# A change to a kernel

A Trainium2 kernel in Tile for eight cores. Each change is traced through the code before it is run; then its result is given, and at the end why.

## The inputs

From the reference program:

~~~python
kernel_name = 'mk_sandwich_d1_jaxref_r4_3a0c24'
~~~

The reference program's inputs, by name, type and shape, before any split over the cores:

~~~text
L0_attn_x: bfloat16 [16, 1024, 256]
L0_attn_Wq: bfloat16 [256, 256]
L0_attn_Wk: bfloat16 [256, 256]
L0_attn_Wv: bfloat16 [256, 256]
L0_attn_Wo: bfloat16 [256, 256]
L0_attn_lambda_q1: bfloat16 [8]
L0_attn_lambda_k1: bfloat16 [8]
L0_attn_lambda_q2: bfloat16 [8]
L0_attn_lambda_k2: bfloat16 [8]
L0_attn_subln_g: bfloat16 [16]
L0_ffn_gate_w: bfloat16 [32, 256]
L0_ffn_gate_b: bfloat16 [32]
L0_ffn_w1: bfloat16 [32, 257, 1024]
L0_ffn_w2: bfloat16 [32, 1025, 256]
~~~

## The kernel

This version passes the check below.

~~~python
import math
import ml_dtypes
import numpy as np
import concourse.bass as bass
import concourse.tile as tile
from concourse import mybir
from concourse.kernels.custom_comms.mesh import tile_mesh_einops_device
from concourse.libnrt import PhysicalAddress
from concourse.replica_groups import get_dma_mask_from_physical, logical_to_physical_core_id
BF = mybir.dt.bfloat16
F32 = mybir.dt.float32
F16 = mybir.dt.float16
I16 = mybir.dt.int16
ACT = mybir.ActivationFunctionType
ALU = mybir.AluOpType
AX = mybir.AxisListType
GROUPS = [list(range(8))]
S = 1024
NT = 8
D = 256
LAMBDA_INIT = 0.8 - 0.6 * math.exp(-0.3 * 12)
EPS = 1e-5
SC = 128.0 * math.log2(math.e)
EXP_BIAS = float(round(127 * 128 - 128 * math.log2(1.5 * 1.0009)))
DVE_STEPS = (1, 6, 9, 14)
FREQ = np.array([1.0, 10.0, 100.0, float.fromhex("0x1.f40002p+9")], np.float32)
SAFE = 60.0
def input_shard_spec():
    ax = ("core_a", "core_b", "hbm")
    return {
        "L0_attn_x": (ax, None, None),
        "L0_ffn_w1": (ax, None, None),
        "L0_ffn_w2": (ax, None, None),
    }
def rope_tables():
    p = np.arange(128)
    col = np.arange(S)
    tok = (col % 128) * 8 + col // 128
    ang = (tok.astype(np.float32)[None, :] * FREQ[(p % 8) // 2][:, None]).astype(np.float32)
    ang = ang.astype(np.float64)
    return np.cos(ang).astype(np.float16), np.sin(ang).astype(np.float16)
def kernel(tc: tile.TileContext, ins: dict, outs: list) -> None:
    from contextlib import ExitStack
    with ExitStack() as ctx:
        _kernel(ctx, tc, ins, outs)
def _kernel(ctx, tc, ins, outs):
    nc = tc.nc
    V, A, G, PE = nc.vector, nc.scalar, nc.gpsimd, nc.tensor
    x_in = ins["L0_attn_x"]
    w1_in, w2_in = ins["L0_ffn_w1"], ins["L0_ffn_w2"]
    out = outs[0]
    const = ctx.enter_context(tc.sbuf_pool(name="const", bufs=1))
    pb = ctx.enter_context(tc.sbuf_pool(name="pb", bufs=2))
    pp = ctx.enter_context(tc.sbuf_pool(name="pp", bufs=11))
    wk = ctx.enter_context(tc.sbuf_pool(name="wk", bufs=2))
    ps_sc = ctx.enter_context(tc.psum_pool(name="ps_sc", bufs=3))
    ps_acc = ctx.enter_context(tc.psum_pool(name="ps_acc", bufs=1))
    ps_m = ctx.enter_context(tc.psum_pool(name="ps_m", bufs=1))
    def inline(arr, name):
        return nc.inline_tensor(np.ascontiguousarray(arr), name=name)
    xs = [pb.tile([128, NT, D], BF, name="xt") for _ in range(2)]
    xv = [x_in[b, :, :].rearrange("(p t) d -> p t d", p=128) for b in range(2)]
    for h in range(4):
        nc.sync.dma_start(out=xs[0][:, 2 * h : 2 * h + 2], in_=xv[0][:, 2 * h : 2 * h + 2])
    wq = {}
    ident = const.tile([128, 128], BF, name="ident")
    for nm in ("Wk", "Wq", "Wv", "Wo"):
        w = const.tile([128, 2, D], BF, name="w_" + nm)
        nc.scalar.dma_start(out=w[:], in_=ins["L0_attn_" + nm][:, :].rearrange("(k p) n -> p k n", p=128))
        wq[nm] = w
        if nm == "Wk":
            nc.scalar.dma_start(out=ident[:], in_=inline(np.eye(128).astype(ml_dtypes.bfloat16), "c_ident")[:, :])
    cos_np, sin_np = rope_tables()
    cosT = const.tile([128, S], F16, name="cosT")
    sinT = const.tile([128, S], F16, name="sinT")
    nc.sync.dma_start(out=cosT[:], in_=inline(cos_np, "c_cos")[:, :])
    nc.sync.dma_start(out=sinT[:], in_=inline(sin_np, "c_sin")[:, :])
    p_ = np.arange(128)
    misc_np = np.zeros((128, 8), np.float32)
    for j in range(4):
        misc_np[:, j] = np.where((p_ % 32) // 8 == j, SC / math.sqrt(8.0), 0.0)
    cmisc = const.tile([128, 8], F32, name="cmisc")
    nc.sync.dma_start(out=cmisc[:], in_=inline(misc_np, "c_misc")[:, :])
    oneh_np = np.zeros((4, 4, 32), np.float32)
    for a in range(4):
        oneh_np[a, a, :] = 1.0
    oneh = const.tile([4, 4, 32], BF, name="oneh")
    nc.sync.dma_start(out=oneh[:], in_=inline(oneh_np.astype(ml_dtypes.bfloat16), "c_oneh")[:, :, :])
    blk = const.tile([128, 16], BF, name="blk")
    blk_np = (p_[:, None] // 8 == np.arange(16)[None, :]).astype(ml_dtypes.bfloat16)
    nc.sync.dma_start(out=blk[:], in_=inline(blk_np, "c_blk")[:, :])
    mhalf = const.tile([128, 16], F32, name="mhalf")
    V.memset(mhalf[:], -0.5)
    lamv = const.tile([128, 4, 8], BF, name="lamv")
    for i, nm in enumerate(("lambda_q1", "lambda_k1", "lambda_q2", "lambda_k2")):
        nc.sync.dma_start(out=lamv[:, i, :], in_=ins["L0_attn_" + nm][:].partition_broadcast(128))
    gsub = const.tile([128, 1], BF, name="gsub")
    for r in range(8):
        nc.gpsimd.dma_start(out=gsub[16 * r : 16 * r + 16, :], in_=ins["L0_attn_subln_g"][:].unsqueeze(1))
    gw = const.tile([32, D], BF, name="gw")
    nc.sync.dma_start(out=gw[:], in_=ins["L0_ffn_gate_w"][:, :])
    gb = const.tile([32, 1], BF, name="gb")
    nc.sync.dma_start(out=gb[:], in_=ins["L0_ffn_gate_b"][:].unsqueeze(1))
    gbf = const.tile([32, 1], F32, name="gbf")
    V.tensor_copy(gbf[:], gb[:])
    w1s = const.tile([128, 4, 2, 1024], BF, name="w1s")
    w2s = const.tile([128, 4, 8, D], BF, name="w2s")
    b1s = const.tile([4, 1024], BF, name="b1s")
    b2s = const.tile([4, D], BF, name="b2s")
    def load_ffn(after):
        for a in range(4):
            V.tensor_copy(w1s[0:1, a, 0, 0:1], after)
            V.tensor_copy(w2s[0:1, a, 0, 0:1], after)
            nc.sync.dma_start(out=w1s[:, a], in_=w1_in[a, 0:256, :].rearrange("(k p) h -> p k h", p=128))
            nc.sync.dma_start(out=w2s[:, a], in_=w2_in[a, 0:1024, :].rearrange("(k p) h -> p k h", p=128))
        nc.sync.dma_start(out=b1s[:], in_=w1_in[:, 256, :])
        nc.sync.dma_start(out=b2s[:], in_=w2_in[:, 1024, :])
    wr = {}
    for nm in ("Wq", "Wk"):
        w = const.tile([128, 2, D], BF, name="wr_" + nm)
        V.tensor_scalar_mul(w[:, :, 0::2], wq[nm][:, :, 1::2], -1.0)
        V.tensor_copy(w[:, :, 1::2], wq[nm][:, :, 0::2])
        wr[nm] = w
    st_ = {"wide": True, "now": 0}
    def mt(shape, dtype, name):
        if st_["wide"]:
            return ps_sc.tile(shape, dtype, name=name, tag="sc")
        return ps_m.tile(shape, dtype, name=name, tag="m")
    late = {}
    def setup_late():
        gs = const.tile([128, 1], F32, name="gs")
        V.tensor_scalar_mul(gs[:], gsub[:], 1.0 - LAMBDA_INIT)
        wo = const.tile([128, 2, D], BF, name="wo")
        V.tensor_scalar_mul(wo[:], wq["Wo"][:], gs[:])
        lp = const.tile([128, 2, 8], F32, name="lp")
        V.tensor_tensor(lp[:], lamv[:, 0::2, :], lamv[:, 1::2, :], ALU.mult)
        ls = const.tile([128, 2], F32, name="ls")
        V.tensor_reduce(ls[:], lp[:], AX.X, ALU.add)
        le = const.tile([128, 2], F32, name="le")
        A.activation(le[:], ls[:], ACT.Exp)
        nlam = const.tile([128, 1], F32, name="nlam")
        V.tensor_tensor(nlam[:], le[:, 1:2], le[:, 0:1], ALU.subtract)
        V.tensor_scalar_add(nlam[:], nlam[:], -LAMBDA_INIT)
        gwT = const.tile([128, 2, 32], BF, name="gwT")
        gp = mt([128, 2, 32], BF, "gp")
        for k in range(2):
            PE.transpose(gp[:, k, :], gw[:, 128 * k : 128 * k + 128], ident[:32, :32])
        V.tensor_copy(gwT[:], gp[:])
        late.update(wo=wo, nlam=nlam, gwT=gwT)
    def rstd_of(mv, n):
        ve = wk.tile([128, NT], F32, name="ve", bufs=4)
        G.tensor_scalar(ve[:, :n], mv[:, :, 1], EPS, None, ALU.add)
        rs = wk.tile([128, NT], F32, name="rs", bufs=4)
        G.tensor_tensor(rs[:, :n], ve[:, :n], mhalf[:, :n], ALU.pow)
        return rs
    def ln_stats(src, n):
        mv = wk.tile([128, NT, 2], F32, name="mv", bufs=4)
        for t in range(n):
            st = wk.tile([128, 6], F32, name="st", bufs=4)
            V.bn_stats(st[:], src(t))
            V.bn_aggr(mv[:, t, :], st[:])
        return mv[:, :n, :], rstd_of(mv[:, :n, :], n)
    class Batch:
        pass
    HOLD, EVAC, WAIT = -1, -2, -3
    def par(*gens):
        live = [[g, 0] for g in gens]
        while live:
            if st_["wide"]:
                live.append(live.pop(0))
            it = next((it for it in live if it[1] <= st_["now"]), None)
            if it:
                try:
                    n = next(it[0]) or 1
                    while n < 0 and not st_["wide"]:
                        yield n
                        n = next(it[0]) or 1
                    it[1] = st_["now"] + max(n, 1) - 1
                except StopIteration:
                    live.remove(it)
                    continue
            yield
    def prep_ln(B, b):
        xt = xs[b]
        B.xn = pb.tile([128, NT, D], BF, name="xn", tag="xn", bufs=1)
        for h in range(4):
            mv, rs = ln_stats(lambda t: xt[:, 2 * h + t, :], 2)
            yield 2
            for t in range(2):
                eng = G if t and st_["wide"] else V
                eng.tensor_scalar(
                    B.xn[:, 2 * h + t, :], xt[:, 2 * h + t, :], mv[:, t, 0:1], rs[:, t : t + 1], ALU.subtract, ALU.mult
                )
            yield
    def load_x1():
        V.tensor_copy(xs[1][0:1, 0, 0:1], Bs[0].kT[0:1, 0, 0:1])
        nc.sync.dma_start(out=xs[1][:], in_=xv[1])
        yield 4
    def prep_xT(B):
        B.xT = pb.tile([128, 2, S], BF, name="xT", bufs=1)
        for t2 in range(4):
            tp = mt([128, 2, 2, 128], BF, "tp")
            for k in range(2):
                for t in range(2):
                    PE.transpose(tp[:, k, t, :], B.xn[:, 2 * t2 + t, 128 * k : 128 * k + 128], ident[:])
            yield EVAC
            V.tensor_copy(B.xT[:, :, 256 * t2 : 256 * t2 + 256], tp[:].rearrange("p k t c -> p k (t c)"))
            yield
    def prep_qk(B, c):
        if c == 0:
            B.kT = pb.tile([128, 2, S], BF, name="kT")
            B.qm = []
            B.big = pb.tile([128, 2, 2, 4], F32, name="big")
            G.memset(B.big[:], 0.0)
        wide = st_["wide"]
        qc = pb.tile([128, 4, S], BF, name="qm", bufs=4)
        B.qm.append(qc)
        n = 512 if wide else 256
        order = [(nm, h) for nm in ("Wk", "Wq") for h in range(S // n)]
        if wide:
            order = [("Wk", 0), ("Wq", 0), ("Wk", 1), ("Wq", 1)]
        add = V if wide else G
        for nm, h in order:
            sl = slice(n * h, n * h + n)
            ts = []
            pa = mt([128, 2, n], F32, "pa")
            for z, w in ((0, wq[nm]), (1, wr[nm])):
                for k in range(2):
                    PE.matmul(pa[:, z, :], w[:, k, 128 * c : 128 * c + 128], B.xT[:, k, sl], start=(k == 0), stop=(k == 1))
                if z == 0:
                    yield HOLD
            yield EVAC
            for z, tab in ((0, cosT), (1, sinT)):
                t1 = wk.tile([128, n], F32, name="t1", bufs=3)
                V.tensor_tensor(t1[:], pa[:, z, :], tab[:, sl], ALU.mult)
                ts.append(t1)
            if nm == "Wk":
                add.tensor_tensor(B.kT[:, c, sl], ts[0][:], ts[1][:], ALU.add)
            else:
                qT = wk.tile([128, n], BF, name="qT", bufs=2)
                yield
                V.tensor_tensor(qT[:], ts[0][:], ts[1][:], ALU.add)
                V.tensor_reduce(B.big[:, c, 1, h : h + 1], qT[:], AX.X, ALU.max, apply_absolute_value=True)
                for j in range(4):
                    V.tensor_scalar_mul(qc[:, j, sl], qT[:], cmisc[:, j : j + 1])
            yield
    def guard(B):
        for c in range(2):
            V.tensor_reduce(B.big[:, c, 0, 0:1], B.kT[:, c, :], AX.X, ALU.max, apply_absolute_value=True)
            yield
        red = wk.tile([128, 2, 2], F32, name="red", bufs=1)
        V.tensor_reduce(red[:], B.big[:], AX.X, ALU.max)
        pr = wk.tile([128, 2, 128], BF, name="pr", bufs=1)
        for c in range(2):
            V.tensor_tensor(
                pr[:, c, :],
                red[:, c, 0:1].broadcast_to([128, 128]),
                red[:, c, 1:2].broadcast_to([128, 128]),
                ALU.mult,
            )
        yield 2
        pg = mt([128, 2, 16], F32, "pg")
        for c in range(2):
            PE.matmul(pg[:, c, :], pr[:, c, :], blk[:], start=True, stop=True)
        yield EVAC
        mx = wk.tile([128, 1], F32, name="mx", bufs=1)
        V.tensor_reduce(mx[:], pg[:].rearrange("p c g -> p (c g)"), AX.X, ALU.max)
        V.tensor_scalar(mx[:], mx[:], SAFE * math.sqrt(8.0), None, ALU.is_le)
        B.unsafe = pb.tile([128, 1], mybir.dt.int32, name="unsafe")
        V.tensor_scalar(B.unsafe[:], mx[:], 0.5, None, ALU.is_lt)
        yield
    def fallback():
        for B, tag in zip(Bs, ("xn", "xT")):
            B.slow = pb.tile([128, NT, D], BF, name="slow" + tag, tag=tag, bufs=1)
            G.memset(B.slow[:], 0.0)
        either = wk.tile([1, 1], mybir.dt.int32, name="either", bufs=1)
        V.tensor_tensor(either[:], Bs[0].unsafe[0:1, :], Bs[1].unsafe[0:1, :], ALU.max)
        yield 4
        reg = nc.values_load(either[0:1, 0:1], min_val=0, max_val=1)
        yield 2
        with tc.If(reg > 0):
            for B in Bs:
                attention_with_max(B)
        yield
    def attention_with_max(B):
        with tc.For_i(0, 2, 1) as jj:
            with tc.For_i(0, NT, 1) as t:
                for c in range(2):
                    qd = wk.tile([128, 2, 128], BF, name="qd", bufs=1)
                    for jl in range(2):
                        V.tensor_copy(qd[:, jl : jl + 1, :], B.qm[c][:, bass.ds(2 * jj + jl, 1), bass.ds(128 * t, 128)])
                    for i in range(4):
                        vd = wk.tile([128, NT, 17], BF, name="vd", bufs=1)
                        V.tensor_copy(vd[:], B.va[:, :, bass.ds(17 * (8 * c + 2 * i) + 17 * jj, 17)])
                        oo = wk.tile([128, 2, 17], F32, name="oo", bufs=1)
                        for jl in range(2):
                            s = ps_sc.tile([128, 2, 512], F32, name="s", tag="sc")
                            for x in range(2):
                                PE.matmul(
                                    s[:, x, :],
                                    qd[32 * i : 32 * i + 32, jl, :],
                                    B.kT[32 * i : 32 * i + 32, c, 512 * x : 512 * x + 512],
                                    start=True,
                                    stop=True,
                                )
                            nm = wk.tile([128, 1], F32, name="nmx", bufs=1)
                            V.tensor_reduce(nm[:], s[:], AX.XY, ALU.max)
                            V.tensor_scalar_mul(nm[:], nm[:], -1.0 / SC)
                            Ps = wk.tile([128, 2, 512], I16, name="Ps", tag="ex_m", bufs=1)
                            A.activation(Ps[:].bitcast(BF), s[:], ACT.Exp, bias=nm[:], scale=1.0 / SC)
                            Pf = Ps[:].bitcast(BF).rearrange("p a b -> p (a b)")
                            tp = mt([128, NT, 128], BF, "tps")
                            for kt in range(NT):
                                PE.transpose(tp[:, kt, :], Pf[:, 128 * kt : 128 * kt + 128], ident[:])
                            PT = wk.tile([128, 2, 512], I16, name="PT", tag="ex_e", bufs=1)
                            Tf = PT[:].bitcast(BF).rearrange("p a b -> p (a b)")
                            V.tensor_copy(Tf, tp[:].rearrange("p k q -> p (k q)"))
                            po = ps_sc.tile([128, 17], F32, name="pos", tag="sc")
                            for kt in range(NT):
                                PE.matmul(po[:], Tf[:, 128 * kt : 128 * kt + 128], vd[:, kt, :], start=(kt == 0), stop=(kt == NT - 1))
                            V.tensor_copy(oo[:, jl, :], po[:])
                        rc = wk.tile([128, 2], F32, name="rcs", bufs=1)
                        V.reciprocal(rc[:].unsqueeze(2), oo[:, :, 16:17])
                        V.tensor_scalar_mul(rc[:, 1:2], rc[:, 1:2], late["nlam"][:])
                        for jl in range(2):
                            V.tensor_scalar_mul(oo[:, jl, 0:16], oo[:, jl, 0:16], rc[:, jl : jl + 1])
                        V.tensor_tensor(oo[:, 0, 0:16], oo[:, 0, 0:16], oo[:, 1, 0:16], ALU.add)
                        V.tensor_tensor(oo[:, 1, 0:16], oo[:, 0, 0:16], oo[:, 0, 0:16], ALU.mult)
                        ss = wk.tile([128, 1], F32, name="sss", bufs=1)
                        V.tensor_reduce(ss[:], oo[:, 1, 0:16], AX.X, ALU.add)
                        G.tensor_scalar(ss[:], ss[:], 1.0 / 16.0, EPS, ALU.mult, ALU.add)
                        G.tensor_tensor(ss[:], ss[:], mhalf[:, 0:1], ALU.pow)
                        V.tensor_scalar_mul(
                            B.slow[:, bass.ds(t, 1), bass.ds(16 * jj + 16 * (8 * c + 2 * i), 16)],
                            oo[:, 0:1, 0:16],
                            ss[:],
                        )
    def prep_v(B):
        B.va = pb.tile([128, NT, 288], BF, name="va")
        vh = B.va[:, :, 0:272].rearrange("p t (h e) -> p t h e", e=17)
        eng = V if st_["wide"] else G
        eng.memset(vh[:, :, :, 16:17], 1.0)
        eng.memset(B.va[:, :, 272:288], 0.0)
        for t in range(NT):
            pv = mt([128, D], F32, "pv")
            for k in range(2):
                PE.matmul(pv[:], B.xT[:, k, 128 * t : 128 * t + 128], wq["Wv"][:, k, :], start=(k == 0), stop=(k == 1))
            yield EVAC
            V.tensor_copy(vh[:, t, :, 0:16], pv[:].rearrange("p (h e) -> p h e", e=16))
            yield
    def normalise(B, hf, c, jj, oTs):
        T = mt([128, 2, 4, 128], BF, "T")
        for jl in range(2):
            for t in range(4):
                PE.transpose(T[:, jl, t, :], oTs[jl][:, 128 * t : 128 * t + 128], ident[:])
            if jl == 0:
                yield HOLD
        yield EVAC
        Tv = T[:].rearrange("p j t (i e) -> p (j t i) e", i=4)
        rc = wk.tile([128, 32], F32, name="rc")
        V.reciprocal(rc[:].unsqueeze(2), Tv[:, :, 16:17])
        V.tensor_scalar_mul(rc[:, 16:32], rc[:, 16:32], late["nlam"][:])
        o = wk.tile([128, 32, 16], F32, name="o", tag="o")
        V.tensor_tensor(o[:], Tv[:, :, 0:16], rc[:].unsqueeze(2).broadcast_to([128, 32, 16]), ALU.mult)
        a = wk.tile([128, 16, 16], F32, name="a")
        G.tensor_tensor(a[:], o[:, 0:16, :], o[:, 16:32, :], ALU.add)
        sq = o[:, 0:16, :]
        G.tensor_tensor(sq, a[:], a[:], ALU.mult)
        yield 3
        ss = wk.tile([128, 16], F32, name="ss")
        V.tensor_reduce(ss[:], sq, AX.X, ALU.add)
        G.tensor_scalar(ss[:], ss[:], 1.0 / 16.0, EPS, ALU.mult, ALU.add)
        rm = wk.tile([128, 16], F32, name="rm")
        G.tensor_tensor(rm[:], ss[:], mhalf[:], ALU.pow)
        G.tensor_tensor(
            B.anv[:, 4 * hf : 4 * hf + 4, c, :, jj, :],
            a[:].rearrange("p (t i) e -> p t i e", t=4),
            rm[:].rearrange("p (t i) -> p t i", t=4).unsqueeze(3).broadcast_to([128, 4, 4, 16]),
            ALU.mult,
        )
        yield
    def post_alloc(B):
        B.x1 = pb.tile([128, NT, D], F32, name="x1", bufs=1)
        B.xg = pb.tile([128, NT, D], BF, name="xg", bufs=1)
        B.lgs = pb.tile([32, S], F32, name="lgs", bufs=1)
        B.W = pb.tile([32, S], BF, name="W", bufs=1)
    def post(B, b, hf):
        while bk.urgent:
            yield WAIT
        I32 = mybir.dt.int32
        V.copy_predicated(
            B.an[:, 4 * hf : 4 * hf + 4, :].rearrange("p t d -> p (t d)").bitcast(I32),
            B.unsafe[:].broadcast_to([128, 2 * D]),
            B.slow[:, 4 * hf : 4 * hf + 4, :].rearrange("p t d -> p (t d)").bitcast(I32),
        )
        if hf == 0:
            post_alloc(B)
        yield from par(*[post_pair(B, b, 4 * hf + 2 * t2) for t2 in range(2)])
    def normal(dst, src, mv, rs):
        if not st_["wide"]:
            for t in range(2):
                V.tensor_scalar(dst[:, t, :], src[:, t, :], mv[:, t, 0:1], rs[:, t : t + 1], ALU.subtract, ALU.mult)
            return
        nmr = wk.tile([128, 2], F32, name="nmr", bufs=4)
        V.scalar_tensor_tensor(nmr[:], mv[:, :, 0], -1.0, rs[:, :2], ALU.mult, ALU.mult)
        for t in range(2):
            A.activation(dst[:, t, :], src[:, t, :], ACT.Identity, scale=rs[:, t : t + 1], bias=nmr[:, t : t + 1])
    def norm_add(po, dst, other, tmp=None):
        tmp = dst if tmp is None else tmp
        if st_["wide"]:
            mv, rs = ln_stats(lambda t: po[:, t, :], 2)
            yield
            normal(tmp, po, mv, rs)
            yield
            V.tensor_tensor(dst, tmp, other, ALU.add)
        else:
            V.tensor_copy(tmp, po[:])
            mv, rs = ln_stats(lambda t: tmp[:, t, :], 2)
            yield 3
            normal(tmp, tmp, mv, rs)
            G.tensor_tensor(dst, tmp, other, ALU.add)
    def post_pair(B, b, t0):
        tp = mt([128, 2, 2, 128], BF, "tpa")
        for k in range(2):
            for t in range(2):
                PE.transpose(tp[:, k, t, :], B.an[:, t0 + t, 128 * k : 128 * k + 128], ident[:])
        aT = wk.tile([128, 2, 2, 128], BF, name="aT")
        yield EVAC
        V.tensor_copy(aT[:], tp[:])
        yield
        po = mt([128, 2, D], F32, "po")
        for t in range(2):
            for k in range(2):
                PE.matmul(po[:, t, :], aT[:, k, t, :], late["wo"][:, k, :], start=(k == 0), stop=(k == 1))
            if t == 0:
                yield HOLD
        x1 = B.x1[:, t0 : t0 + 2, :]
        yield EVAC
        yield from norm_add(po, x1, xs[b][:, t0 : t0 + 2, :])
        yield 3
        mv, rs = ln_stats(lambda t: x1[:, t, :], 2)
        yield 3
        normal(B.xg[:, t0 : t0 + 2, :], x1, mv, rs)
        yield 2
        tg = mt([128, 2, 2, 128], BF, "tpg")
        for k in range(2):
            for t in range(2):
                PE.transpose(tg[:, k, t, :], B.xg[:, t0 + t, 128 * k : 128 * k + 128], ident[:])
        gT = wk.tile([128, 2, 256], BF, name="gT")
        yield EVAC
        V.tensor_copy(gT[:], tg[:].rearrange("p k t c -> p k (t c)"))
        yield
        pl = mt([32, 256], F32, "pl")
        for k in range(2):
            PE.matmul(pl[:], late["gwT"][:, k, :], gT[:, k, :], start=(k == 0), stop=(k == 1))
        yield EVAC
        V.tensor_scalar(B.lgs[:, 128 * t0 : 128 * t0 + 256], pl[:], gbf[:], None, ALU.add)
        yield
    def moe(B, b):
        bg = pb.tile([32, 2, S], F32, name="bg", tag="qm", bufs=4)
        rep, pe = bg[:, 0, :], bg[:, 1, :]
        lgs = B.lgs[:]
        m8 = wk.tile([32, 8], F32, name="m8")
        V.max(m8[:], lgs)
        V.match_replace(rep, m8[:], lgs, -3.0e38)
        nm = wk.tile([32, 1], F32, name="nm")
        V.tensor_scalar_mul(nm[:], m8[:, 0:1], -1.0)
        ssum = wk.tile([32, 1], F32, name="ssum")
        A.activation(pe, lgs, ACT.Exp, bias=nm[:], accum_out=ssum[:])
        yield 1
        V.tensor_tensor(rep, rep, lgs, ALU.not_equal)
        yield 3
        rsm = wk.tile([32, 1], F32, name="rsm")
        V.reciprocal(rsm[:], ssum[:])
        V.scalar_tensor_tensor(B.W[:], pe, rsm[:], rep, ALU.mult, ALU.mult)
        yield 2
        wt = wk.tile([128, NT, 32], BF, name="wt", bufs=1)
        wp = mt([128, NT, 32], BF, "wp")
        for t in range(NT):
            PE.transpose(wp[:, t, :], B.W[:, 128 * t : 128 * t + 128], ident[:32, :32])
        yield EVAC
        V.tensor_copy(wt[:], wp[:])
        yield
        pm = mt([32, D], F32, "pm")
        for t in range(NT):
            PE.matmul(pm[:], wt[:, t, :], B.xg[:, t, :], start=(t == 0), stop=(t == NT - 1))
            if t % 2 and t < 7:
                yield HOLD
        mg = wk.tile([32, D], BF, name="mg", bufs=1)
        yield EVAC
        V.tensor_copy(mg[:], pm[:])
        mr = wk.tile([32, D], BF, name="mr", bufs=1)
        tile_mesh_einops_device(tc, mr[:], mg[:], rearrange="R (S a) c -> S (R a) c", sizes={"a": 4}, replica_groups=GROUPS)
        yield 5
        mT = wk.tile([128, 2, 4, 32], BF, name="mT", bufs=1)
        G.memset(mT[:], 0.0)
        tp = mt([128, 2, 32], BF, "tpr")
        for k in range(2):
            PE.transpose(tp[:, k, :], mr[:, 128 * k : 128 * k + 128], ident[:32, :32])
        yield EVAC
        V.tensor_copy(mT[:, :, :, 0:8].rearrange("p k a r -> p k r a"), tp[:].rearrange("p k (r a) -> p k r a", a=4))
        yield 2
        hs = wk.tile([128, S], BF, name="hs", bufs=1)
        for q in range(4):
            sl = slice(256 * q, 256 * q + 256)
            ph = mt([128, 256], F32, "ph")
            for k in range(2):
                for a in range(4):
                    PE.matmul(ph[32 * a : 32 * a + 32, :], mT[:, k, a, :], w1s[:, a, k, sl], start=(k == 0), stop=False)
            for a in range(4):
                PE.matmul(ph[32 * a : 32 * a + 32, :], oneh[:, a, :], b1s[:, sl], start=False, stop=True)
            yield EVAC
            V.tensor_copy(hs[:, sl], ph[:])
            yield
        yield 1
        A.activation(hs[:], hs[:], ACT.Gelu)
        yield 3
        hT = wk.tile([128, 8, 128], BF, name="hT", bufs=1)
        for q in range(2):
            th = mt([128, 4, 128], BF, "th")
            for k in range(4):
                PE.transpose(th[:, k, :], hs[:, 128 * (4 * q + k) : 128 * (4 * q + k) + 128], ident[:])
            yield EVAC
            V.tensor_copy(hT[:, 4 * q : 4 * q + 4, :], th[:])
            yield
        yield 1
        po2 = mt([128, D], F32, "po2")
        for k in range(8):
            for a in range(4):
                PE.matmul(po2[32 * a : 32 * a + 32, :], hT[:, k, 32 * a : 32 * a + 32], w2s[:, a, k, :], start=(k == 0), stop=False)
            if k % 2:
                yield HOLD
        for a in range(4):
            PE.matmul(po2[32 * a : 32 * a + 32, :], oneh[:, a, :], b2s[:], start=False, stop=True)
        os_ = wk.tile([128, D], BF, name="os_", bufs=1)
        yield EVAC
        V.tensor_copy(os_[:], po2[:])
        oall = wk.tile([32, D], BF, name="oall", bufs=1)
        with tc.collective(replica_groups=GROUPS, shared_outs=[oall[:]], sems=1) as cc:
            (recv,) = cc.sems
            inc = 0
            for a in range(4):
                inc += cc.remote_dma_broadcast_einops(
                    oall[a::4, :], os_[32 * a : 32 * a + 8, :], remote_sem=recv, rearrange="R S c -> S R c"
                )
            cc.wait_inc(recv, inc, acquire=[oall[:]])
        yield 5
        y = pb.tile([128, NT, D], BF, name="y", tag="xn", bufs=1)
        if not st_["wide"]:
            yield from par(*[final(B, b, y, oall, w) for w in range(2)])
            return
        evs = [pb.tile([128, 8, 2, D], BF, name="ev", tag="qm", bufs=4) for _ in range(4)]
        with tc.collective(replica_groups=GROUPS, shared_outs=[ev[:] for ev in evs], sems=4) as cc:
            run(par(*[final(B, b, y, oall, w, (cc, evs)) for w in range(2)]))
    def final(B, b, y, oall, w, direct=None):
        for t2 in (w, w + 2):
            po = mt([128, 2, D], F32, "po")
            for t in range(2):
                tt = 2 * t2 + t
                PE.matmul(po[:, t, :], B.W[:, 128 * tt : 128 * tt + 128], oall[:], start=True, stop=True)
            yo = wk.tile([128, 2, D], F32, name="yo")
            yield EVAC
            yield from norm_add(po, y[:, 2 * t2 : 2 * t2 + 2, :], B.x1[:, 2 * t2 : 2 * t2 + 2, :], yo[:])
            if direct:
                emit_direct(b, y, t2, *direct)
            else:
                emit(b, y, t2)
            yield
    ov = out[:, :, :].rearrange("(r b) (p t) d -> b p r t d", b=2, p=128)
    def emit_direct(b, y, h2, cc, evs):
        ev = evs[h2]
        piece = y[:, 2 * h2 : 2 * h2 + 2]
        for arm in tc.SwitchCoreId([mybir.EngineType.Pool, mybir.EngineType.SP], n=128):
            rank = arm.logical % 8
            if rank:
                root = PhysicalAddress.from_phys(logical_to_physical_core_id(arm.logical - rank))
                cc.remote_dma(
                    ev[:, rank].rearrange("p t d -> p (t d)"),
                    piece.rearrange("p t d -> p (t d)"),
                    remote_sem=cc.sems[h2],
                    pid=root.pnc,
                    routing_id=root.rid,
                    dma_engine_mask=get_dma_mask_from_physical(arm.pa.phys, root.phys),
                )
            else:
                cc.wait_entry_barrier(synchronizes=[ev[:]])
                inc = 0
                for r in range(1, 8):
                    src = logical_to_physical_core_id(arm.logical + r)
                    inc += get_dma_mask_from_physical(src, arm.pa.phys).bit_count()
                cc.wait_inc(cc.sems[h2], inc, acquire=[ev[:]])
                tl = slice(2 * h2, 2 * h2 + 2)
                for r in range(8):
                    nc.sync.dma_start(out=ov[b, :, r, tl], in_=ev[:, r] if r else piece)
    def emit(b, y, h2):
        tl = slice(2 * h2, 2 * h2 + 2)
        ev = pb.tile([128, 8, 2, D], BF, name="ev", tag="qm", bufs=4)
        tile_mesh_einops_device(
            tc,
            ev[:].rearrange("p r t d -> p r (t d)"),
            y[:, tl].rearrange("p t d -> p (t d)"),
            repeat="R p c -> S p R c",
            replica_groups=GROUPS,
        )
        for r in range(8):
            q = nc.scalar if st_["wide"] and r % 2 else nc.sync
            q.dma_start(out=ov[b, :, r, tl], in_=ev[:, r])
    class Background:
        def __init__(self):
            self.q = []
            self.urgent = []
            self.side = []
            self.ready = {"q": 0, "urgent": 0, "side": 0}
            self.held = None
            self.evac = False
        def start(self):
            if self.held and self.evac:
                self.step()
        def add(self, gen, front=False):
            (self.urgent if front else self.q).append(gen)
        def step(self, names=("urgent", "q", "side")):
            for name in (self.held,) if self.held else names:
                gens = getattr(self, name)
                if self.ready[name] > st_["now"] and not self.held:
                    continue
                while gens:
                    try:
                        n = next(gens[0]) or 1
                    except StopIteration:
                        print("BGDONE", gens[0].gi_code.co_name if hasattr(gens[0],"gi_code") else "", name, len(bk_log))
                        gens.pop(0)
                        self.held = None
                        continue
                    if n == WAIT:
                        break
                    self.held = name if n < 0 else None
                    self.evac = n == EVAC
                    self.ready[name] = st_["now"] + n - 1
                    return
        def drain(self, gen):
            while gen in self.q:
                self.ready = dict.fromkeys(self.ready, 0)
                self.step(("q", "side"))
    bk_log = []
    bk = Background()
    def attention_step_qk(B, n, hf, c, j, kt):
        out_ = []
        scs = [ps_sc.tile([128, 2, 512], F32, name="sc", tag="sc") for _ in range(2)]
        for i in range(4):
            PE.matmul(
                scs[i // 2][:, i % 2, :],
                B.kT[32 * i : 32 * i + 32, c, 128 * kt : 128 * kt + 128],
                B.qm[c][32 * i : 32 * i + 32, j, 512 * hf : 512 * hf + 512],
                start=True,
                stop=True,
            )
        todo = None
        for u, sc in enumerate(scs):
            P = pp.tile([128, 2, 512], BF, name="P")
            if u and n % 16 in DVE_STEPS:
                t = wk.tile([128, 2, 512], I16, name="ex_t", bufs=1)
                V.tensor_scalar(t[:], sc[:], EXP_BIAS, 0.0, ALU.add, ALU.max)
                todo = (P, t)
            else:
                A.activation(P[:], sc[:], ACT.Exp, scale=1.0 / SC)
            out_.append(P)
        return out_, todo
    def exp_dve(P, t):
        m = wk.tile([128, 2, 512], I16, name="ex_m", bufs=1)
        e = wk.tile([128, 2, 512], I16, name="ex_e", bufs=1)
        V.tensor_scalar(m[:], t[:], 0x007F, 0x3F00, ALU.bitwise_and, ALU.bitwise_or)
        V.tensor_scalar(e[:], t[:], 0x7F80, None, ALU.bitwise_and)
        V.tensor_tensor(m[:].bitcast(BF), t[:].bitcast(BF), m[:].bitcast(BF), ALU.mult)
        V.tensor_tensor(P[:], e[:].bitcast(BF), m[:].bitcast(BF), ALU.add)
    def attention_step_pv(B, acc, c, j, kt, Ps):
        for i in range(4):
            H = c * 8 + 2 * i + j // 2
            PE.matmul(
                acc[32 * i : 32 * i + 32, :], B.va[:, kt, 17 * H : 17 * H + 32], Ps[i // 2][:, i % 2, :], start=(kt == 0), stop=(kt == NT - 1)
            )
    def run(gen):
        for _ in gen:
            pass
    Bs = [Batch(), Batch()]
    run(prep_ln(Bs[0], 0))
    run(prep_xT(Bs[0]))
    run(prep_qk(Bs[0], 0))
    run(prep_v(Bs[0]))
    setup_late()
    st_["wide"] = False
    need = {}
    def later(key, *gens):
        need[key] = gens[-1]
        for g in gens:
            bk.add(g)
    def when(ready, gen):
        while not ready():
            yield WAIT
        yield from gen
    def mark(gen, B, name):
        yield from gen
        B.done.add(name)
    for B in Bs:
        B.done = set()
    later((0, 1), mark(prep_qk(Bs[0], 1), Bs[0], "qk"))
    later((1, 0), when(lambda: "ln" in Bs[1].done, prep_xT(Bs[1])), prep_qk(Bs[1], 0), prep_v(Bs[1]))
    later((1, 1), mark(prep_qk(Bs[1], 1), Bs[1], "qk"), when(lambda: all("guard" in B.done for B in Bs), fallback()))
    bk.side += [load_x1(), mark(prep_ln(Bs[1], 1), Bs[1], "ln")]
    bk.side += [when(lambda B=B: "qk" in B.done, mark(guard(B), B, "guard")) for B in Bs]
    steps = [
        (b, hf, c, j, kt)
        for b in range(2)
        for hf in range(2)
        for c in range(2)
        for j in range(4)
        for kt in range(NT)
    ]
    LAG = 4
    with tc.manual_schedule(engines={mybir.EngineType.PE, mybir.EngineType.DVE}):
        pend = []
        oTs = []
        acc = ended = todo = None
        seen = set()
        for n in range(len(steps) + LAG):
            st_["now"] = n
            if ended:
                ended()
                ended = None
            bk_log.append(n)
            bk.start()
            if todo:
                exp_dve(*todo)
                todo = None
            if n < len(steps):
                b, hf, c, j, kt = steps[n]
                if (b, c) in need and (b, c) not in seen:
                    seen.add((b, c))
                    bk.drain(need[(b, c)])
                Ps, todo = attention_step_qk(Bs[b], n, hf, c, j, kt)
                pend.append((steps[n], Ps))
            if n == 8:
                load_ffn(pend[0][1][0][0:1, 0, 0:1])
            if n >= LAG:
                (b, hf, c, j, kt), Ps = pend.pop(0)
                B = Bs[b]
                if kt == 0:
                    acc = ps_acc.tile([128, 512], F32, name="acc")
                    if j == 0 and c == 0 and hf == 0:
                        B.an = pb.tile([128, NT, D], BF, name="an")
                        B.anv = B.an[:].rearrange("p t (c i jj e) -> p t c i jj e", c=2, i=4, jj=2)
                attention_step_pv(B, acc, c, j, kt, Ps)
                if kt == NT - 1:
                    def ended(acc=acc, B=B, b=b, hf=hf, c=c, j=j):
                        oT = wk.tile([128, 512], BF, name="oT", bufs=4)
                        V.tensor_copy(oT[:], acc[:])
                        oTs.append(oT)
                        if j % 2:
                            bk.add(normalise(B, hf, c, j // 2, oTs[-2:]), front=True)
                            if j == 3 and c == 1:
                                bk.add(post(B, b, hf))
                                if hf == 1:
                                    bk.add(moe(B, b))
            if not ended:
                bk.step()
        ended()
    st_["wide"] = True
    bk.held = None
    while bk.urgent:
        st_["now"] += 100
        bk.step(("urgent",))
    bk.q = [par(*bk.q[:-1])] + bk.q[-1:]
    while bk.urgent or bk.held or bk.q or bk.side:
        st_["now"] += 100
        bk.step()
~~~

## The check

Each version is built for the chip and then run in the instruction-level simulator with its race detector on. The run must end, and the outputs must be finite and agree with the reference within bounds. A version can fail by a data race, a semaphore race, a deadlock, NaN or inf, wrong values, a read of memory that it has not written, or a refusal by the build. The simulator fills memory that was never written with NaN and refuses most reads of bytes that still belong to an earlier tile. Tile gives a tile its slot at its first write; tiles of one tag take their slots in the order in which the code first writes them, while other ready work may be reordered; a deadlock over slots is found when the kernel is built.

## Change 1, to the kernel above

~~~diff
--- before.py
+++ after.py
@@ -385,7 +385,7 @@
         B.lgs = pb.tile([32, S], F32, name="lgs", bufs=1)
         B.W = pb.tile([32, S], BF, name="W", bufs=1)
     def post(B, b, hf):
-        while bk.urgent:
+        while bk.urgent or not Bs[0].slow:
             yield WAIT
         I32 = mybir.dt.int32
         V.copy_predicated(
@@ -393,8 +393,6 @@
             B.unsafe[:].broadcast_to([128, 2 * D]),
             B.slow[:, 4 * hf : 4 * hf + 4, :].rearrange("p t d -> p (t d)").bitcast(I32),
         )
-        if hf == 0:
-            post_alloc(B)
         yield from par(*[post_pair(B, b, 4 * hf + 2 * t2) for t2 in range(2)])
     def normal(dst, src, mv, rs):
         if not st_["wide"]:
@@ -702,6 +700,7 @@
         B.done.add(name)
     for B in Bs:
         B.done = set()
+        B.slow = None
     later((0, 1), mark(prep_qk(Bs[0], 1), Bs[0], "qk"))
     later((1, 0), when(lambda: "ln" in Bs[1].done, prep_xT(Bs[1])), prep_qk(Bs[1], 0), prep_v(Bs[1]))
     later((1, 1), mark(prep_qk(Bs[1], 1), Bs[1], "qk"), when(lambda: all("guard" in B.done for B in Bs), fallback()))
@@ -746,6 +745,7 @@
                 if kt == 0:
                     acc = ps_acc.tile([128, 512], F32, name="acc")
                     if j == 0 and c == 0 and hf == 0:
+                        post_alloc(B)
                         B.an = pb.tile([128, NT, D], BF, name="an")
                         B.anv = B.an[:].rearrange("p t (c i jj e) -> p t c i jj e", c=2, i=4, jj=2)
                 attention_step_pv(B, acc, c, j, kt, Ps)
@@ -757,9 +757,11 @@
                         if j % 2:
                             bk.add(normalise(B, hf, c, j // 2, oTs[-2:]), front=True)
                             if j == 3 and c == 1:
-                                bk.add(post(B, b, hf))
-                                if hf == 1:
-                                    bk.add(moe(B, b))
+                                if hf == 0:
+                                    bk.side.append(mark(post(B, b, 0), B, "post"))
+                                else:
+                                    bk.add(post(B, b, 1))
+                                    bk.add(when(lambda B=B: "post" in B.done, moe(B, b)))
             if not ended:
                 bk.step()
         ended()
@@ -768,7 +770,8 @@
     while bk.urgent:
         st_["now"] += 100
         bk.step(("urgent",))
-    bk.q = [par(*bk.q[:-1])] + bk.q[-1:]
+    bk.q = [par(*bk.side, *bk.q[:-1])] + bk.q[-1:]
+    bk.side = []
     while bk.urgent or bk.held or bk.q or bk.side:
         st_["now"] += 100
         bk.step()
~~~

### Trace

1. The hunks in order.
 - `post`: the wait becomes `while bk.urgent or not Bs[0].slow`, and the call `post_alloc(B)` is removed.
 - Setup: `B.slow = None` for both batches.
 - Main loop: `post_alloc(B)` is called at hf=0, c=0, j=0, kt=0. It makes the handles x1, xg, lgs and W, each one tag of pool `pb` with `bufs=1`.
 - `ended`: the hf=0 half of `post` goes to `bk.side` under a "post" mark. The hf=1 half stays in `bk.q`, and `moe` waits for the mark.
 - Tail: leftover side generators join the `par`, and `bk.side` is emptied.
 - No semaphore, shape or index changes. The PSUM tag touched is "m" of `ps_m` (bufs=1), through the moved generators.

2. `B.slow = None` and its test. `fallback` sets `B.slow` for both batches in one segment before its first yield, followed by `G.memset(B.slow[:], 0.0)`. A `post` that starts afterwards therefore reads written bytes. `post` may run between that memset and the `tc.If`, because `fallback` yields 4 and then 2. In that case the copy_predicated would see zeros where an unsafe batch needs real values. With `unsafe` equal to 0 nothing is copied, so this is harmless for tame inputs. The input ranges are not printed, so it remains only a possible value fault.

3. The early `post_alloc`. Its calls come at n=4 for batch 0 and n=132 for batch 1. Does the call at 132 take the slots from batch 0? No: a tile gets its slot at its first write. Batch 0 also keeps its own handles in `Bs[0]`. The call itself is harmless, and what matters is when x1, xg and lgs of batch 1 are first written.

4. PSUM tag "m" with two queues. Every `mt` tile is followed by HOLD or EVAC yields until its DVE reader is emitted. `step` sets `self.held = name if n < 0 else None` and then runs only the held queue. Inner negative values pass through `par` by `while n < 0 and not st_["wide"]: yield n`. The side therefore cannot open a second "m" tile in between. This closes.

5. wk tiles when post(B0,0) and post(B0,1) interleave. aT and gT have two slots. Within one `par`, the earlier pair is resumed first and consumes its aT in its next segment, so one `par` leaves about one aT and one gT pending. Two generators then need two of each. The tags mv and rs have `bufs=4`, and four pairs hold one each. These just fit.

6. When do the generators run? Per 16 values of n there are 14 `bk.step()` calls, since `if not ended` skips two. A `normalise` takes three of them (HOLD, EVAC, last part), leaving about 11 for q and side. EVAC parts run through `bk.start()`.
 - prep_qk narrow: four Wk items at 2 steps and four Wq items at 3, which is 20.
 - prep_qk(B0,1) ends near n=25. prep_xT(B1) then waits for "ln", which side supplies by about n=42.
 - prep_xT 4, prep_qk 20, prep_v 8 and prep_qk 20 make 52 steps, about 76 values of n, so q reaches `fallback` near n=118.
 - Two guards of about five steps each bring the allocation of `slow` to about n=133.

7. Batch 0 after that. Step index 127 has `kt == NT - 1` at n=131, so `ended()` at n=132 queues post(B0,1) and moe(B0). The urgent normalise keeps post(B0,1) waiting until about n=137. One post_pair is about eight steps: tpa, po HOLD, po EVAC, the addition, the statistics, the second normalisation, tpg and pl. A post of two pairs is 16. moe is about 32: top values and softmax 3, wp 1, pm 4, exchange 1, tpr 1, ph 4, Gelu parts 2, th 2 and a pause 1, po2 5, collective 1, final 8. Even ignoring post(B0,0) and all pauses, 48 steps at 11 per 16 end near n=207. The pauses (`yield 5` twice, several `yield 3`) and the "post" wait on 16 more side steps push it to roughly 230 to 250.

8. Batch 1, first half. Index 191 gives `ended()` at n=196, which appends post(B1,0) to `bk.side`. Its conditions are `bk.urgent` empty and `Bs[0].slow` set. The normalise added at n=196 clears near n=201, and `slow` was set long before. Does any line hold post(B1,0) back until moe(B0) is through? The former q order did: post(B0,1), moe(B0), post(B1,0). The new code has only `when(lambda B=B: "post" in B.done, moe(B, b))`, which concerns moe of the same batch. No such line remains.

9. Does side get steps while moe(B0) is unfinished? In `step`, a q with `self.ready[name] > st_["now"]` is passed over, and side follows. After `tile_mesh_einops_device` comes `yield 5`, after Gelu `yield 3`, and after the last collective `yield 5`. In final, `norm_add` yields 3. In one such window of about three steps the side emits the tpa transposes with EVAC, then po HOLD and po EVAC. The next `bk.start()` emits `V.tensor_copy(tmp, po[:])` with tmp = dst = `B.x1[:, t0 : t0 + 2, :]` of batch 1. Even if one window is too short, progress is kept for the next.

10. What does that copy need? x1 has one slot, held by Bs[0].x1 until all its accessors have finished. Among them is final(B0): `G.tensor_tensor(dst, tmp, other, ALU.add)` with other = `B.x1` of batch 0, emitted later. That addition needs tmp = yo, which DVE writes by `V.tensor_copy(tmp, po[:])` and `normal`. PE and DVE are under `tc.manual_schedule`, so DVE keeps the emitted order and those writes stand behind the blocked copy into the new x1. The cycle is: new x1 waits for the release of old x1, old x1 waits for the Pool addition, the addition waits for DVE work, and that DVE work waits behind the write of new x1. Reordering on Pool cannot break it. xg and lgs (`bufs=1`) follow x1 within the same pair: moe(B0) reads xg in the pm matmuls and lgs at its start, so they could form the same cycle if moe is still earlier.

11. Correction to step 3: the early handles are harmless, but the order of first write and last read on those single slots is no longer safe.

12. The tail. `par(*bk.side, *bk.q[:-1])` picks up leftover posts, and the last moe waits by its mark. This adds no fault.

13. Weighing. The one-slot x1 is written for batch 1 while final(B0) is still to be emitted. The fixed DVE order makes the cycle the same on every schedule. The build finds it before any run. The early read of `slow` in step 2 is conditional on the data and comes later. The forecast is a deadlock over slots at build; the uncertainty is in the step counts.

Verdict before the run: it deadlocks (chance of passing: 10 in 100).

### Result

The version deadlocked.

~~~text
concourse.bass_interp.DeadlockException: Deadlock detected!
Tile x1_3162 (needed by I-6409, InstTensorCopy from kernel.py::415) is waiting for a slot of tag 'x1' (without tag= or offset=, a tile's tag is its name) of pool 'pb' (bufs=1); all of that tag's slots are held by x1_441.
Tile tpa_6441 (needed by I-6442, InstMatmult from kernel.py::424) is waiting for a slot of tag 'm' of pool 'ps_m' (bufs=1); all of that tag's slots are held by po_6389.
If the tiles on a line above must be live at the same time, raise bufs= for their tag or give some of them another tag.
Core 0, ins I-6412, InstBNStats from kernel.py::160 deadlocked waiting for instruction I-6409, InstTensorCopy from kernel.py::415 to complete in instruction I-6412
Core 0, ins I-6413, InstBNStatsAggregate from kernel.py::161 deadlocked waiting for instruction I-6412, InstBNStats from kernel.py::160 to complete in instruction I-6413
Core 0, ins I-6415, InstBNStats from kernel.py::160 deadlocked waiting for instruction I-6409, InstTensorCopy from kernel.py::415 to complete in instruction I-6415
Core 0, ins I-6415, InstBNStats from kernel.py::160 deadlocked waiting for instruction I-6413, InstBNStatsAggregate from kernel.py::161 to start in instruction I-6415
Core 0, ins I-6415, InstBNStats from kernel.py::160 deadlocked waiting for instruction I-6412, InstBNStats from kernel.py::160 to start in instruction I-6415
Core 0, ins I-6416, InstBNStatsAggregate from kernel.py::161 deadlocked waiting for instruction I-6415, InstBNStats from kernel.py::160 to complete in instruction I-6416
Core 0, ins I-6418, InstTensorScalarPtr from kernel.py::152 deadlocked waiting for instruction I-6413, InstBNStatsAggregate from kernel.py::161 to complete in instruction I-6418
Core 0, ins I-6418, InstTensorScalarPtr from kernel.py::152 deadlocked waiting for instruction I-6416, InstBNStatsAggregate from kernel.py::161 to complete in instruction I-6418
[cut]
~~~

## Trying a fix

Step 10 holds. `I-6409`, the `V.tensor_copy(tmp, po[:])` at line 415, needs `x1_3162` while `x1_441` of batch 0 holds the one slot. The repair tried here keeps both batch 1 posts behind moe(B0), and behind `fallback`'s `tc.If`, the queue order that step 2 shows lost.

~~~diff
--- before.py
+++ after.py
@@ -386,5 +386,5 @@
         B.W = pb.tile([32, S], BF, name="W", bufs=1)
     def post(B, b, hf):
-        while bk.urgent or not Bs[0].slow:
+        while bk.urgent or "slow" not in Bs[0].done or (b and "moe" not in Bs[0].done):
             yield WAIT
         I32 = mybir.dt.int32
@@ -704,5 +704,5 @@
     later((0, 1), mark(prep_qk(Bs[0], 1), Bs[0], "qk"))
     later((1, 0), when(lambda: "ln" in Bs[1].done, prep_xT(Bs[1])), prep_qk(Bs[1], 0), prep_v(Bs[1]))
-    later((1, 1), mark(prep_qk(Bs[1], 1), Bs[1], "qk"), when(lambda: all("guard" in B.done for B in Bs), fallback()))
+    later((1, 1), mark(prep_qk(Bs[1], 1), Bs[1], "qk"), when(lambda: all("guard" in B.done for B in Bs), mark(fallback(), Bs[0], "slow")))
     bk.side += [load_x1(), mark(prep_ln(Bs[1], 1), Bs[1], "ln")]
     bk.side += [when(lambda B=B: "qk" in B.done, mark(guard(B), B, "guard")) for B in Bs]
@@ -762,5 +762,5 @@
                                 else:
                                     bk.add(post(B, b, 1))
-                                    bk.add(when(lambda B=B: "post" in B.done, moe(B, b)))
+                                    bk.add(when(lambda B=B: "post" in B.done, mark(moe(B, b), B, "moe")))
             if not ended:
                 bk.step()
~~~

No batch 1 write of x1, xg or lgs is emitted before the last batch 0 reader, so the fixed DVE order cannot close the cycle. The waits form a chain: guards, fallback, post(B0,0), moe(B0), post(B1,0). No SBUF is added. If moe(B0) reaches the tail, the wide `par` resumes it while the posts wait. The remaining risk is four pairs interleaved over the two aT and gT slots, or a late fault after the old stop. Chance of passing: 80 in 100.

The patched version passed the check.

The pass confirms that the `"moe"` wait removes the slot deadlock; the patched version was not run on a chip. It cures the fault and gives up the overlap of post(B1,0) with moe(B0). No run tested the `"slow"` hunk alone. `B.slow = None` is now read by nothing and could go.

## Why change 1 failed

The deciding rule is that a tag with `bufs=1` serves one tile until that tile is released, and the message itself gives it. The printed lines do not name the batch 0 use that still holds `x1_441`; that it is the addition in `final` is read from the code. Before the change the FIFO `bk.q` protected these lines: post(B0,1), moe(B0) and post(B1,0) stood in it in that order, so the last readers of batch 0 were emitted before the first write of batch 1 on the fixed DVE order.

On a chip. The build stops while the instructions are being ordered, so no program exists and nothing reaches a chip.

The trace in hindsight. Steps 8 and 10 decided it. One window of step 9 is false: `final` runs inside `par`, which keeps the `yield 3` of `norm_add` to itself and yields 1 to `step`, so q stays ready and side gets nothing there. The pauses that `moe` yields itself remain.

Step 4 says "Every `mt` tile is followed by HOLD or EVAC yields". `gp` and `tps` have none; each is copied out in the same segment, so the conclusion stands.

Step 6 gives guards "about five steps"; each takes four.

Step 7 counts "exchange 1" and "collective 1", but both run in the continuation started by `bk.start()`. Its own list sums to 33, not 32; the true count is 31, before the steps that `par` spends idle in `final`. The 230 to 250 is a guess.

The patched version closes the xg and lgs doubt of step 10 with the same `"moe"` wait, and the `slow` doubt of step 2 with the `"slow"` mark. No result shown tells whether any batch was unsafe, so the second doubt was not shown to occur.

To carry over. When a generator moves from a FIFO queue to one that fills its gaps, check each tag whose slots may all be held when it first writes a new tile. On an engine whose order is fixed, no remaining use of the tile that must free the slot may depend on work emitted behind that write.
